# A change to a kernel

A Trainium2 kernel in Tile. Each change is traced through the code before it is run; then its result is given, and at the end why.

## The reference

~~~python
import numpy as np
import jax
import jax.numpy as jnp
def _softmax(x, axis=-1):
    return jax.nn.softmax(x, axis=axis)
def _gelu(x):
    return jax.nn.gelu(x, approximate=True)
def _silu(x):
    return jax.nn.silu(x)
def _sigmoid(x):
    return jax.nn.sigmoid(x)
def _layernorm(x, axis=-1, eps=1e-05):
    m = jnp.mean(x, axis=axis, keepdims=True)
    v = jnp.var(x, axis=axis, keepdims=True)
    return (x - m) / jnp.sqrt(v + eps)
def _scatter_add(tgt, idx, src, axis=0):
    return tgt.at[idx].add(src)
def _segment_sum(src, seg, n):
    return jax.ops.segment_sum(src, seg, n)
kernel_name = 'mk_gnn_preln_d1_gnn_r16_510f3c'
def setup_inputs(seed: int=0):
    np.random.seed(seed)
    _w = jnp.asarray
    def _rec_inputs():
        import jax
        import jax.numpy as jnp
        _gk = jax.random.key(seed)
        x = -0.000202 + 1 * jax.random.normal(jax.random.fold_in(_gk, 1), (6250, 128), jnp.float32)
        _s = jax.random.randint(jax.random.fold_in(_gk, 2), (100000,), 0, 6250, jnp.int32)
        _d = jax.random.randint(jax.random.fold_in(_gk, 3), (100000,), 0, 6250, jnp.int32)
        _loop = jnp.arange(6250, dtype=jnp.int32)
        src = jnp.concatenate([_s, _d, _loop])
        dst = jnp.concatenate([_d, _s, _loop])
        _o = jnp.argsort(dst, stable=True)
        src = src[_o]
        dst = dst[_o]
        return (x, src, dst)
    x, src, dst = _rec_inputs()
    def _L0_gnn_setup():
        import jax, jax.numpy as jnp
        import numpy as np
        N = 3125
        E = 50000
        IN_C, HID_C, OUT_C = (128, 256, 128)
        EPS = 1e-05
        def _lin_params(key, out_f, in_f, bias=True):
            kw, kb = jax.random.split(key)
            bound = 1.0 / np.sqrt(in_f)
            W = jax.random.uniform(kw, (out_f, in_f), jnp.float32, -bound, bound)
            if bias:
                b = jax.random.uniform(kb, (out_f,), jnp.float32, -bound, bound)
                return (W, b)
            return (W, None)
        def _mean_agg(x, src, dst, n):
            msg_sum = jax.ops.segment_sum(x[src], dst, num_segments=n)
            cnt = jax.ops.segment_sum(jnp.ones((src.shape[0], 1), x.dtype), dst, num_segments=n)
            return msg_sum / jnp.maximum(cnt, 1.0)
        def _sage_conv(x, src, dst, Wl, bl, Wr):
            agg = _mean_agg(x, src, dst, x.shape[0])
            out = agg @ Wl.T + bl + x @ Wr.T
            return out
        def _batch_norm(x, gamma, beta):
            mu = jnp.mean(x, axis=0)
            var = jnp.mean(jnp.square(x - mu), axis=0)
            return (x - mu) * jax.lax.rsqrt(var + EPS) * gamma + beta
        key = jax.random.key(seed)
        ks = jax.random.split(key, 12)
        x = jax.random.normal(ks[0], (N, IN_C), jnp.float32)
        edge_index = jax.random.randint(ks[1], (2, E), 0, N, dtype=jnp.int64)
        Wl0, bl0 = _lin_params(ks[2], HID_C, IN_C)
        Wr0, _ = _lin_params(ks[3], HID_C, IN_C, bias=False)
        Wl1, bl1 = _lin_params(ks[4], HID_C, HID_C)
        Wr1, _ = _lin_params(ks[5], HID_C, HID_C, bias=False)
        Wl2, bl2 = _lin_params(ks[6], OUT_C, HID_C)
        Wr2, _ = _lin_params(ks[7], OUT_C, HID_C, bias=False)
        gamma0 = jnp.ones((HID_C,), jnp.float32)
        beta0 = jnp.zeros((HID_C,), jnp.float32)
        gamma1 = jnp.ones((HID_C,), jnp.float32)
        beta1 = jnp.zeros((HID_C,), jnp.float32)
        return {'x': x, 'edge_index': edge_index, 'Wl0': Wl0, 'bl0': bl0, 'Wr0': Wr0, 'gamma0': gamma0, 'beta0': beta0, 'Wl1': Wl1, 'bl1': bl1, 'Wr1': Wr1, 'gamma1': gamma1, 'beta1': beta1, 'Wl2': Wl2, 'bl2': bl2, 'Wr2': Wr2}
    _L0_gnn_all = _L0_gnn_setup()
    _L0_gnn_in = {k: v for k, v in _L0_gnn_all.items() if k in ('Wl0', 'bl0', 'Wr0', 'gamma0', 'beta0', 'Wl1', 'bl1', 'Wr1', 'gamma1', 'beta1', 'Wl2', 'bl2', 'Wr2')}
    del _L0_gnn_all
    return {'x': x, 'src': src, 'dst': dst, 'L0_gnn_Wl0': _L0_gnn_in['Wl0'], 'L0_gnn_bl0': _L0_gnn_in['bl0'], 'L0_gnn_Wr0': _L0_gnn_in['Wr0'], 'L0_gnn_gamma0': _L0_gnn_in['gamma0'], 'L0_gnn_beta0': _L0_gnn_in['beta0'], 'L0_gnn_Wl1': _L0_gnn_in['Wl1'], 'L0_gnn_bl1': _L0_gnn_in['bl1'], 'L0_gnn_Wr1': _L0_gnn_in['Wr1'], 'L0_gnn_gamma1': _L0_gnn_in['gamma1'], 'L0_gnn_beta1': _L0_gnn_in['beta1'], 'L0_gnn_Wl2': _L0_gnn_in['Wl2'], 'L0_gnn_bl2': _L0_gnn_in['bl2'], 'L0_gnn_Wr2': _L0_gnn_in['Wr2']}
def reference(x, src, dst, L0_gnn_Wl0, L0_gnn_bl0, L0_gnn_Wr0, L0_gnn_gamma0, L0_gnn_beta0, L0_gnn_Wl1, L0_gnn_bl1, L0_gnn_Wr1, L0_gnn_gamma1, L0_gnn_beta1, L0_gnn_Wl2, L0_gnn_bl2, L0_gnn_Wr2):
    import jax
    import jax.numpy as jnp
    def _L0_gnn_ref(x, edge_index, Wl0, bl0, Wr0, gamma0, beta0, Wl1, bl1, Wr1, gamma1, beta1, Wl2, bl2, Wr2):
        import jax, jax.numpy as jnp
        import numpy as np
        N = 3125
        E = 50000
        IN_C, HID_C, OUT_C = (128, 256, 128)
        EPS = 1e-05
        def _lin_params(key, out_f, in_f, bias=True):
            kw, kb = jax.random.split(key)
            bound = 1.0 / np.sqrt(in_f)
            W = jax.random.uniform(kw, (out_f, in_f), jnp.float32, -bound, bound)
            if bias:
                b = jax.random.uniform(kb, (out_f,), jnp.float32, -bound, bound)
                return (W, b)
            return (W, None)
        def _mean_agg(x, src, dst, n):
            msg_sum = jax.ops.segment_sum(x[src], dst, num_segments=n)
            cnt = jax.ops.segment_sum(jnp.ones((src.shape[0], 1), x.dtype), dst, num_segments=n)
            return msg_sum / jnp.maximum(cnt, 1.0)
        def _sage_conv(x, src, dst, Wl, bl, Wr):
            agg = _mean_agg(x, src, dst, x.shape[0])
            out = agg @ Wl.T + bl + x @ Wr.T
            return out
        def _batch_norm(x, gamma, beta):
            mu = jnp.mean(x, axis=0)
            var = jnp.mean(jnp.square(x - mu), axis=0)
            return (x - mu) * jax.lax.rsqrt(var + EPS) * gamma + beta
        src, dst = (edge_index[0], edge_index[1])
        h = _sage_conv(x, src, dst, Wl0, bl0, Wr0)
        h = jax.nn.relu(_batch_norm(h, gamma0, beta0))
        h = _sage_conv(h, src, dst, Wl1, bl1, Wr1)
        h = jax.nn.relu(_batch_norm(h, gamma1, beta1))
        h = _sage_conv(h, src, dst, Wl2, bl2, Wr2)
        return jax.nn.log_softmax(h, axis=-1)
    edge_index = jnp.stack([src, dst])
    h = jnp.maximum(_layernorm(x, axis=-1), 0.0)
    x = x + _L0_gnn_ref(h, edge_index, L0_gnn_Wl0, L0_gnn_bl0, L0_gnn_Wr0, L0_gnn_gamma0, L0_gnn_beta0, L0_gnn_Wl1, L0_gnn_bl1, L0_gnn_Wr1, L0_gnn_gamma1, L0_gnn_beta1, L0_gnn_Wl2, L0_gnn_bl2, L0_gnn_Wr2)
    return x
_drawn_inputs = setup_inputs
def setup_inputs(seed=0):
    import zlib
    import numpy as np
    out = dict(_drawn_inputs(seed))
    spreads = {'L0_gnn_gamma0': (1.0, 0.6),
     'L0_gnn_beta0': (0.0, 0.8),
     'L0_gnn_gamma1': (1.0, 0.6),
     'L0_gnn_beta1': (0.0, 0.8)}
    factors = {'L0_gnn_Wl0': 3.239,
     'L0_gnn_bl0': 8.0,
     'L0_gnn_Wl1': 3.851,
     'L0_gnn_bl1': 8.0,
     'L0_gnn_bl2': 8.0}
    for name, (base, spread) in spreads.items():
        noise = np.random.default_rng([zlib.crc32(name.encode()), seed]).standard_normal(out[name].shape)
        drawn = base * np.exp(spread * noise) if base else spread * noise
        out[name] = jnp.asarray(drawn.astype(out[name].dtype))
    for name, factor in factors.items():
        out[name] = (out[name] * factor).astype(out[name].dtype)
    return out
~~~

## The kernel

This version passes the check below. Parts that the changes do not touch are left out, as marked.

~~~python
from contextlib import ExitStack
import concourse.bass as bass
import concourse.tile as tile
from concourse import mybir
from concourse.masks import make_identity
from concourse._compat import with_exitstack
F32 = mybir.dt.float32
I32 = mybir.dt.int32
AF = mybir.ActivationFunctionType
ALU = mybir.AluOpType
AX = mybir.AxisListType
PSUM = bass.MemoryType.PSUM
DRAM = bass.MemoryType.DRAM
P = 128
N = 6250
E = 206250
NB = (N + P - 1) // P
NP = NB * P
TAIL = N - (NB - 1) * P
EP, EC = 125, 1650
CPG = 2
GE = CPG * P
NG = (E + NB * (GE - 1)) // GE
NCH = NG * CPG
EMPTY = 255
LB = 14
EPS = 1e-5
# ... lines 28 to 34 stand in the diff
    src,
    dst,
    wl0,
    wr0,
    wl1,
    wr1,
    w2,
    bl0,
    bl1,
    bl2,
    gamma0,
    beta0,
    gamma1,
    beta1,
    out,
):
    nc = tc.nc
    const = ctx.enter_context(tc.tile_pool(name="const", bufs=1))
    dram = ctx.enter_context(tc.tile_pool(name="dram", bufs=1, space=DRAM))
    ps_tr = ctx.enter_context(tc.tile_pool(name="ps_tr", bufs=2, space=PSUM))
    ps_lin = ctx.enter_context(tc.tile_pool(name="ps_lin", bufs=3, space=PSUM))
    ps_agg = ctx.enter_context(tc.tile_pool(name="ps_agg", bufs=3, space=PSUM))
    slots = dram.tile([P * NCH, 1], I32, name="slots")
    table0 = dram.tile([NP, 128], F32, name="table0")
    table1 = dram.tile([NP, 256], F32, name="table1")
    table2 = dram.tile([NP, 128], F32, name="table2")
    slots_pc = slots.rearrange("(p c) o -> p (c o)", p=P)
    ident = const.tile([P, P], F32, name="ident")
    make_identity(nc, ident)
    ones = const.tile([P, P], F32, name="ones")
    nc.vector.memset(ones, 1.0)
    iota_i = const.tile([P, P], I32, name="iota_i")
    nc.gpsimd.iota(iota_i, pattern=[[1, P]], base=0, channel_multiplier=0)
    iota = const.tile([P, P], F32, name="iota")
    nc.vector.tensor_copy(iota, iota_i)
    part_i = const.tile([P, 1], I32, name="part_i")
    nc.gpsimd.iota(part_i, pattern=[[0, 1]], base=0, channel_multiplier=1)
    part = const.tile([P, 1], F32, name="part")
    nc.vector.tensor_copy(part, part_i)
    before = const.tile([P, P], F32, name="before")
    nc.vector.tensor_scalar(before, iota, part, None, op0=ALU.is_gt)
    idx = const.tile([P, NCH], I32, name="idx")
    words = const.tile([P, NCH], I32, name="words")
    lo = const.tile([P, NCH], F32, name="lo")
    gbin = const.tile([1, NG], I32, name="gbin")
    rcnt = const.tile([P, NB], F32, name="rcnt")
    x_sb = const.tile([P, NB, 128], F32, name="x_sb")
    hT = const.tile([P, 2, NP], F32, name="hT")
    wl0_sb = const.tile([P, 256], F32, name="wl0_sb")
    wr0_sb = const.tile([P, 256], F32, name="wr0_sb")
    wl1_sb = const.tile([P, 2, 256], F32, name="wl1_sb")
    wr1_sb = const.tile([P, 2, 256], F32, name="wr1_sb")
    w2_sb = const.tile([P, 2, 256], F32, name="w2_sb")
    vec = {}
    for name, ap in (("bl0", bl0), ("bl1", bl1), ("gamma0", gamma0), ("beta0", beta0),
                     ("gamma1", gamma1), ("beta1", beta1)):
        vec[name] = const.tile([P, 2], F32, name=f"v_{name}")
    bl2_b = const.tile([P, 128], F32, name="bl2_b")
    def load_rest():
        nc.sync.dma_start(x_sb[:, :NB - 1, :], x[:(NB - 1) * P, :].rearrange("(b p) f -> p b f", p=P))
        nc.vector.memset(x_sb[:, NB - 1, :], 0.0)
        nc.sync.dma_start(x_sb[:TAIL, NB - 1, :], x[(NB - 1) * P:, :])
        nc.scalar.dma_start(wl0_sb, wl0)
        nc.scalar.dma_start(wr0_sb, wr0)
        nc.scalar.dma_start(wl1_sb, wl1.rearrange("(k p) o -> p k o", p=P))
        nc.scalar.dma_start(wr1_sb, wr1.rearrange("(k p) o -> p k o", p=P))
        nc.scalar.dma_start(w2_sb, w2.rearrange("(k p) o -> p k o", p=P))
        for name, ap in (("bl0", bl0), ("bl1", bl1), ("gamma0", gamma0), ("beta0", beta0),
                         ("gamma1", gamma1), ("beta1", beta1)):
            nc.scalar.dma_start(vec[name], ap)
        nc.scalar.dma_start(bl2_b, bl2.to_broadcast([P, 128]))
    with tc.tile_pool(name="edges", bufs=1) as ep, tc.tile_pool(name="edges2", bufs=2) as ep2:
        dst_i = ep.tile([EP, EC], I32, name="dst_i")
        src_i = ep.tile([EP, EC], I32, name="src_i")
        nc.sync.dma_start(dst_i, dst)
        nc.sync.dma_start(src_i, src)
        load_rest()
        nc.gpsimd.memset(words, EMPTY)
        nc.sync.dma_start(slots_pc, words)
        hi_i = ep.tile([EP, EC], I32, name="hi_i")
        hi = ep.tile([EP, EC], F32, name="hi")
        nc.vector.tensor_scalar(hi_i, dst_i, 7, None, op0=ALU.logical_shift_right)
        nc.vector.tensor_copy(hi, hi_i)
        nc.vector.tensor_scalar(dst_i, dst_i, 127, None, op0=ALU.bitwise_and)
        nc.vector.tensor_scalar(src_i, src_i, 8, None, op0=ALU.logical_shift_left)
        nc.vector.tensor_tensor(src_i, src_i, dst_i, op=ALU.bitwise_or)
        cnt = ep.tile([EP, NB], F32, name="cnt")
        for b in range(NB):
            eq = ep2.tile([EP, EC], F32, name="eq")
            nc.vector.tensor_scalar(eq, hi, float(b), None, op0=ALU.is_equal, op1=ALU.add,
                                    accum_out=cnt[:, b:b + 1])
# ... lines 126 to 129 left out
        pl = ps_lin.tile([P, 512], F32, name="lin")
# ... lines 131 to 134 left out
        base = ep.tile([P, NB], F32, name="base")
# ... lines 136 to 157 left out
        nc.vector.scalar_tensor_tensor(slot, slot, float(NCH), hi_i, op0=ALU.mult, op1=ALU.add)
# ... lines 159 to 167 left out
        nc.gpsimd.iota(g_i, pattern=[[1, NG]], base=0, channel_multiplier=0)
# ... lines 169 to 173 left out
    with tc.tile_pool(name="ln", bufs=1) as lp, tc.tile_pool(name="ln3", bufs=3) as lp3:
        stats = lp.tile([P, NB, 6], F32, name="stats")
        mv = lp.tile([P, NB, 2], F32, name="mv")
        rstd = lp.tile([P, NB], F32, name="rstd")
# ... lines 178 to 183 left out
        for b0 in range(0, NB, 4):
# ... lines 185 to 192 left out
            pt = ps_tr.tile([P, 512], F32, name="tr")
# ... lines 194 to 200 left out
    work = ctx.enter_context(tc.tile_pool(name="work", bufs=2))
    ohp = ctx.enter_context(tc.tile_pool(name="ohp", bufs=8))
    def aggregate(table, f, rows, fw, acc, ahead):
        nc.vector.memset(acc, 0.0)
        pend = []
        bins = {}
        def finish(g, oh, r):
            pa = ps_agg.tile([P, 512], F32, name="agg")
            for k in range(CPG):
                nc.tensor.matmul(pa[:, :fw], oh[:, k, :], r[:, k, :fw], start=(k == 0), stop=(k == CPG - 1))
            if g not in bins:
                _, vals = nc.values_load_multi_w_load_instructions(
                    gbin[0:1, g:g + LB], engines=[mybir.EngineType.DVE], min_val=0, max_val=NB - 1,
                    skip_runtime_bounds_check_because="a count of at most NB - 1 comparisons that hold")
                bins.update(zip(range(g, g + LB), vals))
            to = acc[:, bass.ds(bins.pop(g) * fw, fw)]
            nc.vector.tensor_add(to, to, pa[:, :fw])
        for g in range(NG):
            r = rows(g)
            for k in range(CPG):
                c = g * CPG + k
                nc.gpsimd.indirect_dma_start(
                    out=r[:, k, :f], out_offset=None, in_=table,
                    in_offset=bass.IndirectOffsetOnAxis(ap=idx[:, c:c + 1], axis=0))
            oh = ohp.tile([P, CPG, P], F32, name="oh")
            nc.vector.tensor_tensor(
                oh, iota.unsqueeze(1).to_broadcast([P, CPG, P]),
                lo[:, g * CPG:(g + 1) * CPG].unsqueeze(2).to_broadcast([P, CPG, P]), op=ALU.is_equal)
            pend.append((g, oh, r))
            if len(pend) > ahead:
                finish(*pend.pop(0))
        for p in pend:
            finish(*p)
    def linear(aggs, wl, wr, hin, bias, stats):
        nk = len(hin)
        for ci, c0 in enumerate(range(0, NP, CW)):
            w = min(CW, NP - c0)
            aT = work.tile([P, 2, CW], F32, name="aT")
            for k in range(nk):
                pt = ps_tr.tile([P, 512], F32, name="tr")
                for i in range(w // P):
                    nc.tensor.transpose(pt[:, i * P:(i + 1) * P], aggs(c0 // P + i, k), ident)
                nc.scalar.copy(aT[:, k, :w], pt[:, :w])
            got = []
            for o in range(2):
                pl = ps_lin.tile([P, 512], F32, name="lin")
                for k in range(nk):
                    nc.tensor.matmul(pl[:, :w], wl[k][:, o * P:(o + 1) * P], aT[:, k, :w],
                                     start=(k == 0), stop=False)
                for k in range(nk):
                    nc.tensor.matmul(pl[:, :w], wr[k][:, o * P:(o + 1) * P], hT[:, hin[k], c0:c0 + w],
                                     start=False, stop=(k == nk - 1))
                got.append(pl)
            v = min(w, N - c0)
            for o in range(2):
                nc.scalar.activation(hT[:, o, c0:c0 + w], got[o][:, :w], AF.Identity, bias=bias[:, o:o + 1])
                nc.vector.bn_stats(stats[:, o, ci, :], hT[:, o, c0:c0 + v])
    def norm_factors(stats, gamma):
        mv = work.tile([P, 2, 2], F32, name="bmv")
        sc = work.tile([P, 2], F32, name="bsc")
        for o in range(2):
            nc.vector.bn_aggr(mv[:, o, :], stats[:, o].rearrange("p c s -> p (c s)"))
        nc.vector.tensor_scalar(sc, mv[:, :, 1], EPS, None, op0=ALU.add)
        nc.scalar.activation(sc, sc, AF.Sqrt)
        nc.vector.reciprocal(sc, sc)
        nc.vector.tensor_mul(sc, sc, gamma)
        return mv, sc
    def norm(c0, w, mv, sc, beta):
        for o in range(2):
            h = hT[:, o, c0:c0 + w]
            nc.vector.tensor_scalar(h, h, mv[:, o, 0:1], sc[:, o:o + 1], op0=ALU.subtract, op1=ALU.mult)
            nc.scalar.activation(h, h, AF.Relu, bias=beta[:, o:o + 1])
    nchunk = (NP + CW - 1) // CW
    stats0 = const.tile([P, 2, nchunk, 6], F32, name="stats0")
    stats1 = const.tile([P, 2, nchunk, 6], F32, name="stats1")
    with tc.tile_pool(name="l0", bufs=1) as l0:
        acc = l0.tile([P, NB * 129], F32, name="acc0")
        ring = [l0.tile([P, CPG, 129], F32, name=f"ring{i}") for i in range(8)]
        for r in ring:
            nc.vector.memset(r[:, :, 128:129], 1.0)
        aggregate(table0, 128, lambda g: ring[g % len(ring)], 129, acc, 5)
        a3 = acc.rearrange("p (b f) -> p b f", f=129)
        nc.vector.tensor_scalar(rcnt, a3[:, :, 128], 1.0, None, op0=ALU.max)
        nc.vector.reciprocal(rcnt, rcnt)
        nc.vector.tensor_mul(a3[:, :, :128], a3[:, :, :128], rcnt.unsqueeze(2).to_broadcast([P, NB, 128]))
        linear(lambda b, k: a3[:, b, :128], [wl0_sb], [wr0_sb], [1], vec["bl0"], stats0)
    mv, sc = norm_factors(stats0, vec["gamma0"])
    for c0 in range(0, NP, CW):
        w = min(CW, NP - c0)
        norm(c0, w, mv, sc, vec["beta0"])
        st = work.tile([P, CW // P, 256], F32, name="st")
        for i in range(w // P):
            pt = ps_tr.tile([P, 512], F32, name="tr")
            for o in range(2):
                nc.tensor.transpose(pt[:, o * P:(o + 1) * P], hT[:, o, c0 + i * P:c0 + (i + 1) * P], ident)
            nc.scalar.copy(st[:, i, :], pt[:, :256])
        nc.sync.dma_start(table1[c0:c0 + w, :].rearrange("(b p) f -> p b f", p=P), st[:, :w // P, :])
    with tc.tile_pool(name="l1", bufs=1) as l1, tc.tile_pool(name="l1r", bufs=7) as l1r:
        acc = l1.tile([P, NB * 256], F32, name="acc1")
        aggregate(table1, 256, lambda g: l1r.tile([P, CPG, 256], F32, name="rows1"), 256, acc, 5)
        a3 = acc.rearrange("p (b f) -> p b f", f=256)
        nc.vector.tensor_mul(a3, a3, rcnt.unsqueeze(2).to_broadcast([P, NB, 256]))
        linear(lambda b, k: a3[:, b, k * P:(k + 1) * P], [wl1_sb[:, 0], wl1_sb[:, 1]],
               [wr1_sb[:, 0], wr1_sb[:, 1]], [0, 1], vec["bl1"], stats1)
    with tc.tile_pool(name="l2", bufs=1) as l2, tc.tile_pool(name="l2r", bufs=8) as l2r, \
            tc.tile_pool(name="fin", bufs=2) as fin:
        own = l2.tile([P, NB, 128], F32, name="own")
        mv, sc = norm_factors(stats1, vec["gamma1"])
        for c0 in range(0, NP, CW):
            w = min(CW, NP - c0)
            norm(c0, w, mv, sc, vec["beta1"])
            st = work.tile([P, CW // P, 256], F32, name="st")
            for i in range(w // P):
                pl = ps_lin.tile([P, 512], F32, name="lin")
                for k in range(2):
                    nc.tensor.matmul(pl[:, :256], hT[:, k, c0 + i * P:c0 + (i + 1) * P], w2_sb[:, k, :],
                                     start=(k == 0), stop=(k == 1))
                nc.scalar.copy(st[:, i, :128], pl[:, :128])
                nc.vector.tensor_add(own[:, c0 // P + i, :], pl[:, 128:256], bl2_b)
            nc.sync.dma_start(table2[c0:c0 + w, :].rearrange("(b p) f -> p b f", p=P), st[:, :w // P, :128])
        acc = l2.tile([P, NB * 128], F32, name="acc2")
        aggregate(table2, 128, lambda g: l2r.tile([P, CPG, 128], F32, name="rows2"), 128, acc, 5)
        a3 = acc.rearrange("p (b f) -> p b f", f=128)
        nb = 7
        for b0 in range(0, NB, nb):
            s = slice(b0, b0 + nb)
            full = [P, nb, 128]
            v = a3[:, s, :]
            nc.vector.tensor_mul(v, v, rcnt[:, s].unsqueeze(2).to_broadcast(full))
            nc.vector.tensor_add(v, v, own[:, s, :])
            m = fin.tile([P, nb], F32, name="m")
            nc.vector.tensor_reduce(m, v, AX.X, ALU.max)
            nc.vector.tensor_sub(v, v, m.unsqueeze(2).to_broadcast(full))
            e = fin.tile(full, F32, name="e")
            nc.scalar.activation(e, v, AF.Exp)
            l = fin.tile([P, nb], F32, name="l")
            nc.vector.tensor_reduce(l, e, AX.X, ALU.add)
            nc.scalar.activation(l, l, AF.Ln)
            nc.vector.tensor_sub(v, v, l.unsqueeze(2).to_broadcast(full))
            o = fin.tile(full, F32, name="o")
            nc.vector.tensor_add(o, v, x_sb[:, s, :])
            whole = min(nb, NB - 1 - b0)
# ... lines 343 to 348 stand in the diff
    from concourse.bass_utils import run_bass_kernel_spmd
    a = {k.replace("L0_gnn_", ""): np.asarray(v) for k, v in inputs.items()}
    def halves(v):
# ... lines 352 to 359 stand in the diff
        "wr1": a["Wr1"].T,
        "w2": np.concatenate([a["Wl2"].T, a["Wr2"].T], axis=1),
        "bl0": halves(a["bl0"]),
        "bl1": halves(a["bl1"]),
        "bl2": a["bl2"].reshape(1, 128),
        "gamma0": halves(a["gamma0"]),
        "beta0": halves(a["beta0"]),
        "gamma1": halves(a["gamma1"]),
# ... lines 368 to 380 stand in the diff
~~~

## The check

Each version is built for the chip and then run in the instruction-level simulator with its race detector on. The run must end, and the outputs must be finite and agree with the reference within bounds. A version can fail by a data race, a semaphore race, a deadlock, NaN or inf, wrong values, a read of memory that it has not written, or a refusal by the build. The simulator fills memory that was never written with NaN and refuses most reads of bytes that still belong to an earlier tile. Tile gives a tile its slot at its first write; tiles of one tag take their slots in the order in which the code first writes them, while other ready work may be reordered; a deadlock over slots is found when the kernel is built.

## Change 1, to the kernel above

~~~diff
--- before.py
+++ after.py
@@ -28,7 +28,7 @@
 CW = 512
 assert EP * EC == E and NG % LB == 0
 @with_exitstack
-def gnn_kernel(
+def general_kernel(
     ctx: ExitStack,
     tc: tile.TileContext,
     x,
@@ -343,6 +343,450 @@
             nc.sync.dma_start(out[b0 * P:(b0 + whole) * P, :].rearrange("(b p) f -> p b f", p=P), o[:, :whole, :])
             if whole < nb:
                 nc.sync.dma_start(out[(NB - 1) * P:, :], o[:TAIL, whole, :])
+BF16 = mybir.dt.bfloat16
+F32R = mybir.dt.float32r
+HB = 7
+TILES = [(0, 256)] + [(256 + CW * i, CW) for i in range(11)] + [(256 + CW * 11, 384)]
+assert TILES[-1][0] + TILES[-1][1] == NP and NB % HB == 0
+NT = len(TILES)
+NPC = 25
+WS = 128
+WSTEP = 16
+NW = (E - WS) // WSTEP + 1
+SR = 375
+NS = E // SR
+PB = 8
+HI = 2 * NB
+BATCHES = [(0, 1), (1, 2), (3, 4), (7, 6), (13, 6), (19, 6)]
+def load_weights(nc, const, a):
+    w = {}
+    for name, shape in (("wl0", [P, 256]), ("wr0", [P, 256])):
+        w[name] = const.tile(shape, F32, name=f"f_{name}")
+        nc.scalar.dma_start(w[name], a[name])
+    for name in ("wl1", "wr1", "w2"):
+        w[name] = const.tile([P, 2, 256], F32, name=f"f_{name}")
+        nc.scalar.dma_start(w[name], a[name].rearrange("(k p) o -> p k o", p=P))
+    for name in ("bl0", "bl1", "gamma0", "beta0", "gamma1", "beta1"):
+        w[name] = const.tile([P, 2], F32, name=f"f_{name}")
+        nc.scalar.dma_start(w[name], a[name])
+    w["bl2"] = const.tile([P, 128], F32, name="f_bl2")
+    nc.scalar.dma_start(w["bl2"], a["bl2"].to_broadcast([P, 128]))
+    return w
+def interleave(*streams):
+    order = []
+    for k, s in enumerate(streams):
+        order += [((i + 0.5) / len(s), k, f) for i, f in enumerate(s)]
+    for _, _, f in sorted(order, key=lambda o: o[:2]):
+        f()
+@with_exitstack
+def dense_kernel(ctx: ExitStack, tc: tile.TileContext, a, flag):
+    nc = tc.nc
+    x, src, dst, out = a["x"], a["src"], a["dst"], a["out"]
+    const = ctx.enter_context(tc.tile_pool(name="fconst", bufs=1))
+    dram = ctx.enter_context(tc.tile_pool(name="fdram", bufs=1, space=DRAM))
+    misc = ctx.enter_context(tc.tile_pool(name="misc", bufs=2, space=PSUM))
+    io = ctx.enter_context(tc.tile_pool(name="io", bufs=2))
+    packed = dram.tile([E, 1], I32, name="packed")
+    windows = dram.tile([NW + 1, WS], I32, name="windows")
+    h0_d = dram.tile([P, NP], F32, name="h0_d")
+    rc_d = dram.tile([NPC, 256], F32, name="rc_d")
+    adj_d = [dram.tile([P, NB * w], BF16, name=f"adj_d{t}") for t, (_, w) in enumerate(TILES)]
+    raw_d = [[dram.tile([P, 2, w], F32, name=f"raw{n}_d{t}") for t, (_, w) in enumerate(TILES)] for n in range(2)]
+    hn_d = [dram.tile([P, 2, w], F32, name=f"hn_d{t}") for t, (_, w) in enumerate(TILES)]
+    p01 = ExitStack()
+    early = p01.enter_context(tc.tile_pool(name="early", bufs=1))
+    samp_i = early.tile([1, NS], I32, name="samp_i")
+    nc.scalar.dma_start(samp_i, dst.rearrange("(r c) -> c r", c=SR)[0:1, :])
+    ident = const.tile([P, P], F32, name="f_ident")
+    make_identity(nc, ident)
+    ident_b = const.tile([P, P], BF16, name="f_ident_b")
+    nc.vector.tensor_copy(ident_b, ident)
+    ones = const.tile([P, P], F32, name="f_ones")
+    nc.vector.memset(ones, 1.0)
+    d0 = const.tile([P, NPC], F32, name="d0")
+    lo_iota = const.tile([P, 128, 4], BF16, name="lo_iota")
+    col_iota = const.tile([P, NB, 16, 2], BF16, name="col_iota")
+    cnt = const.tile([P, 2, NPC], F32, name="cnt")
+    stats = [const.tile([P, 2, NT, 6], F32, name=f"f_stats{n}") for n in range(2)]
+    key = p01.enter_context(tc.tile_pool(name="key", bufs=1))
+    lo_key = key.tile([P, NPC * P], BF16, name="lo_key")
+    col_key = key.tile([P, NPC * P], BF16, name="col_key")
+    x0p = p01.enter_context(tc.tile_pool(name="x0p", bufs=1))
+    x0 = x0p.tile([P, NB, 3, 128], BF16, name="x0")
+    ohp = p01.enter_context(tc.tile_pool(name="f_ohp", bufs=2))
+    sc = ExitStack()
+    pack = sc.enter_context(tc.tile_pool(name="pack", bufs=1))
+    s2 = sc.enter_context(tc.tile_pool(name="s2", bufs=2))
+    s3 = sc.enter_context(tc.tile_pool(name="s3", bufs=3))
+    dst_i = pack.tile([EP, EC], I32, name="f_dst_i")
+    src_i = pack.tile([EP, EC], I32, name="f_src_i")
+    nc.sync.dma_start(dst_i, dst.rearrange("(p c) -> p c", p=EP))
+    nc.sync.dma_start(src_i, src.rearrange("(p c) -> p c", p=EP))
+    nc.vector.tensor_scalar(dst_i, dst_i, 13, None, op0=ALU.logical_shift_left)
+    nc.vector.tensor_tensor(dst_i, dst_i, src_i, op=ALU.bitwise_or)
+    nc.sync.dma_start(packed.rearrange("(p c) o -> p (c o)", p=EP), dst_i)
+    head = NW // 16
+    pk = packed[0:WS, 0:1]
+    nc.sync.dma_start(
+        windows[:16 * head, :].rearrange("(a b) c -> a b c", a=16),
+        bass.AP(pk.tensor, pk.offset, [[WSTEP * head, 16], [WSTEP, head], [1, WS]]))
+    if NW > 16 * head:
+        nc.scalar.dma_start(
+            windows[16 * head:NW, :], bass.AP(pk.tensor, pk.offset + WSTEP * 16 * head, [[WSTEP, NW - 16 * head], [1, WS]]))
+    nc.scalar.dma_start(windows[NW:, :], bass.AP(pk.tensor, pk.offset + E - WS, [[WS, 1], [1, WS]]))
+    it = pack.tile([P, NB * 32], I32, name="f_it")
+    nc.gpsimd.iota(it[:, :NPC], pattern=[[256, NPC]], base=0, channel_multiplier=2)
+    nc.vector.tensor_copy(d0, it[:, :NPC])
+    it2 = pack.tile([P, NB * 32], I32, name="f_it2")
+    nc.gpsimd.iota(it2[:, :512], pattern=[[1, 128], [0, 4]], base=0, channel_multiplier=0)
+    nc.vector.tensor_copy(lo_iota.rearrange("p a b -> p (a b)"), it2[:, :512])
+    nc.gpsimd.iota(it, pattern=[[1, NB], [0, 16], [NB, 2]], base=0, channel_multiplier=0)
+    nc.vector.tensor_copy(col_iota.rearrange("p a b c -> p (a b c)"), it)
+    samp_f = early.tile([1, NS], F32, name="samp_f")
+    nc.vector.tensor_copy(samp_f, samp_i)
+    samp = early.tile([P, NS], F32, name="samp")
+    half = NS // 2
+    for i in range(2):
+        ps = misc.tile([P, 512], F32, name="m")
+        nc.tensor.matmul(ps[:, :half], ones[0:1, :], samp_f[:, i * half:(i + 1) * half], start=True, stop=True)
+        nc.vector.tensor_copy(samp[:, i * half:(i + 1) * half], ps[:, :half])
+    c1 = early.tile([P, NPC], F32, name="c1")
+    r_i = early.tile([P, NPC], I32, name="r_i")
+    c2 = early.tile([P, NPC], F32, name="c2")
+    row_i = early.tile([P, NPC], I32, name="row_i")
+    dst_rows = dst.rearrange("(r c) -> r c", c=SR)
+    def find(q0, n):
+        s = slice(q0, q0 + n)
+        for q in range(q0, q0 + n):
+            junk = s2.tile([P, NS], F32, name="junk")
+            nc.vector.tensor_scalar(junk, samp, d0[:, q:q + 1], None, op0=ALU.is_lt, op1=ALU.add, accum_out=c1[:, q:q + 1])
+        nc.vector.tensor_scalar(r_i[:, s], c1[:, s], -1.0, 0.0, op0=ALU.add, op1=ALU.max)
+        for q in range(q0, q0 + n):
+            g = s3.tile([P, SR], I32, name="g")
+            nc.gpsimd.indirect_dma_start(out=g, out_offset=None, in_=dst_rows,
+                                         in_offset=bass.IndirectOffsetOnAxis(ap=r_i[:, q:q + 1], axis=0))
+            junk = s2.tile([P, SR], F32, name="junk2")
+            nc.vector.tensor_scalar(junk, g, d0[:, q:q + 1], None, op0=ALU.is_lt, op1=ALU.add, accum_out=c2[:, q:q + 1])
+        nc.vector.scalar_tensor_tensor(row_i[:, s], r_i[:, s], float(SR), c2[:, s], op0=ALU.mult, op1=ALU.add)
+        nc.vector.tensor_scalar(row_i[:, s], row_i[:, s], WSTEP.bit_length() - 1, None, op0=ALU.logical_shift_right)
+        nc.vector.tensor_scalar(row_i[:, s], row_i[:, s], float(NW), None, op0=ALU.min)
+    def keys(q0, n):
+        win = s2.tile([P, n, WS], I32, name="win")
+        for i in range(n):
+            nc.gpsimd.indirect_dma_start(out=win[:, i, :], out_offset=None, in_=windows,
+                                         in_offset=bass.IndirectOffsetOnAxis(ap=row_i[:, q0 + i:q0 + i + 1], axis=0))
+        t_i = s2.tile([P, n, WS], I32, name="t_i")
+        dl = s2.tile([P, n, WS], F32, name="dl")
+        nc.vector.tensor_scalar(t_i, win, 13, None, op0=ALU.logical_shift_right)
+        for i in range(n):
+            q = q0 + i
+            nc.vector.tensor_scalar(dl[:, i, :], t_i[:, i, :], d0[:, q:q + 1], None, op0=ALU.subtract)
+            for k in range(2):
+                junk = s2.tile([P, WS], F32, name="junk3")
+                nc.vector.tensor_scalar(junk, dl[:, i, :], float(k), None, op0=ALU.is_equal, op1=ALU.add,
+                                        accum_out=cnt[:, k, q:q + 1])
+        nc.vector.tensor_scalar(t_i, win, 7, 63, op0=ALU.logical_shift_right, op1=ALU.bitwise_and)
+        nc.vector.tensor_scalar(win, win, 127, None, op0=ALU.bitwise_and)
+        kb = s2.tile([P, n, 2, WS], BF16, name="kb")
+        nc.vector.scalar_tensor_tensor(kb[:, :, 1, :], dl, float(NB), t_i, op0=ALU.mult, op1=ALU.add)
+        nc.scalar.copy(kb[:, :, 0, :], win)
+        for i0 in range(0, n, 4):
+            m = min(4, n - i0)
+            pt = misc.tile([P, 2, 4, P], BF16, name="m")
+            for i in range(m):
+                for k in range(2):
+                    nc.tensor.transpose(pt[:, k, i, :], kb[:, i0 + i, k, :], ident_b)
+            c = (q0 + i0) * P
+            nc.scalar.copy(lo_key[:, c:c + m * P], pt[:, 0, :m, :].rearrange("p a b -> p (a b)"))
+            nc.scalar.copy(col_key[:, c:c + m * P], pt[:, 1, :m, :].rearrange("p a b -> p (a b)"))
+        pt = misc.tile([P, 512], F32, name="m")
+        for k in range(2):
+            nc.tensor.transpose(pt[:n, k * P:(k + 1) * P], cnt[:, k, q0:q0 + n], ident)
+        rc = s2.tile([8, P, 2], F32, name="f_rc")
+        for k in range(2):
+            nc.vector.tensor_scalar(rc[:n, :, k], pt[:n, k * P:(k + 1) * P], 1.0, None, op0=ALU.max)
+        nc.vector.reciprocal(rc[:n], rc[:n])
+        nc.sync.dma_start(rc_d[q0:q0 + n, :].rearrange("q (p k) -> q p k", k=2), rc[:n])
+    find(*BATCHES[0])
+    find(*BATCHES[1])
+    keys(*BATCHES[0])
+    w = load_weights(nc, const, a)
+    GB = 7
+    for b0 in range(0, NB, GB):
+        xt = s2.tile([P, GB, 128], F32, name="xt")
+        whole = min(GB, NB - 1 - b0)
+        nc.sync.dma_start(xt[:, :whole, :], x[b0 * P:(b0 + whole) * P, :].rearrange("(b p) f -> p b f", p=P))
+        if whole < GB:
+            nc.vector.memset(xt[:, whole, :], 0.0)
+            nc.sync.dma_start(xt[:TAIL, whole, :], x[(NB - 1) * P:, :])
+        st = s2.tile([P, GB, 6], F32, name="st")
+        mv = s2.tile([P, GB, 2], F32, name="mv")
+        rstd = s2.tile([P, GB], F32, name="rstd")
+        for i in range(GB):
+            nc.vector.bn_stats(st[:, i, :], xt[:, i, :])
+            nc.vector.bn_aggr(mv[:, i, :], st[:, i, :])
+        nc.vector.tensor_scalar(rstd, mv[:, :, 1], EPS, None, op0=ALU.add)
+        nc.scalar.activation(rstd, rstd, AF.Sqrt)
+        nc.vector.reciprocal(rstd, rstd)
+        for i in range(GB):
+            nc.vector.tensor_scalar(xt[:, i, :], xt[:, i, :], mv[:, i, 0:1], rstd[:, i:i + 1],
+                                    op0=ALU.subtract, op1=ALU.mult)
+        nc.scalar.activation(xt, xt, AF.Relu)
+        for i0 in range(0, GB, 4):
+            m = min(4, GB - i0)
+            pt = misc.tile([P, 512], F32, name="m")
+            for i in range(m):
+                nc.tensor.transpose(pt[:, i * P:(i + 1) * P], xt[:, i0 + i, :], ident)
+            ht = s2.tile([P, 512], F32, name="ht")
+            nc.scalar.copy(ht[:, :m * P], pt[:, :m * P])
+            nc.sync.dma_start(h0_d[:, (b0 + i0) * P:(b0 + i0 + m) * P], ht[:, :m * P])
+        part = [x0[:, b0:b0 + GB, k, :] for k in range(3)]
+        nc.scalar.copy(part[0], xt)
+        nc.vector.tensor_sub(xt, xt, part[0])
+        nc.scalar.copy(part[1], xt)
+        nc.vector.tensor_sub(part[2], xt, part[1])
+    keys(*BATCHES[1])
+    for b in BATCHES[2:]:
+        find(*b)
+        keys(*b)
+    sc.close()
+    ps = ExitStack()
+    build_ps = ps.enter_context(tc.tile_pool(name="build_ps", bufs=2, space=PSUM))
+    agg_ps = ps.enter_context(tc.tile_pool(name="agg_ps", bufs=2, space=PSUM))
+    adj_pools = [ps.enter_context(tc.tile_pool(name=f"adj{i}", bufs=1)) for i in range(2)]
+    l0 = ps.enter_context(tc.tile_pool(name="f_l0", bufs=2))
+    adj = {}
+    def build(t):
+        c0, wd = TILES[t]
+        at = adj[t] = adj_pools[(t + 1) % 2].tile([P, NB, CW], BF16, name="adj")
+        steps = []
+        for g in range(wd // 32):
+            p0 = c0 // 2 + 16 * g
+            oh = {}
+            def one_hots(p0=p0, oh=oh):
+                ck = ohp.tile([P, 16, 2], BF16, name="ck")
+                nc.vector.tensor_copy(ck, col_key[:, p0:p0 + 16].unsqueeze(2).to_broadcast([P, 16, 2]))
+                lo = oh["lo"] = ohp.tile([P, 4, 128, 4], BF16, name="lo_oh")
+                nc.vector.tensor_tensor(
+                    lo, lo_iota.unsqueeze(1).to_broadcast([P, 4, 128, 4]),
+                    lo_key[:, p0:p0 + 16].rearrange("p (g n) -> p g n", n=4).unsqueeze(2).to_broadcast([P, 4, 128, 4]),
+                    op=ALU.is_equal)
+                col = oh["col"] = ohp.tile([P, NB, 32], BF16, name="col_oh")
+                nc.vector.tensor_tensor(
+                    col, col_iota.rearrange("p h a b -> p h (a b)"),
+                    ck.rearrange("p a b -> p (a b)").unsqueeze(1).to_broadcast([P, NB, 32]), op=ALU.is_equal)
+            def products(j, g=g, oh=oh):
+                if j == 0:
+                    one_hots(oh=oh)
+                pb = build_ps.tile([P, 2, 512], F32, name="pb")
+                for i in range(PB):
+                    n = j * PB + i
+                    k = 2 * (i % 4)
+                    nc.tensor.matmul(
+                        pb[:, i // 4, :NB * 8].rearrange("p (h d) -> p h d", d=8)[:, :, k:k + 2],
+                        oh["lo"][:, n // 4, :, n % 4], oh["col"][:, :, 2 * n:2 * n + 2], start=True, stop=True)
+                d = 32 * g + 16 * j
+                nc.scalar.copy(at[:, :, d:d + 16].rearrange("p h (b d) -> p b h d", b=2),
+                               pb[:, :, :NB * 8].rearrange("p b (h d) -> p b h d", d=8))
+            steps += [lambda j=j, f=products: f(j) for j in range(2)]
+        def store():
+            for h0 in range(0, NB, HB):
+                nc.sync.dma_start(adj_d[t].rearrange("p (h d) -> p h d", d=wd)[:, h0:h0 + HB, :], at[:, h0:h0 + HB, :wd])
+        return steps + [store]
+    def linear(t, agg, wl, wr, hin, bias, n, raw):
+        c0, wd = TILES[t]
+        v = min(wd, N - c0)
+        nk = len(wl)
+        steps = []
+        def half_of(o):
+            pl = misc.tile([P, 512], F32, name="m")
+            for k in range(nk):
+                nc.tensor.matmul(pl[:, :wd], wr[k][:, o * P:(o + 1) * P], hin[k], start=(k == 0), stop=False)
+            for k in range(nk):
+                nc.tensor.matmul(pl[:, :wd], wl[k][:, o * P:(o + 1) * P], agg[k], start=False, stop=(k == nk - 1))
+            nc.scalar.activation(raw[:, o, :wd], pl[:, :wd], AF.Identity, bias=bias[:, o:o + 1])
+            nc.vector.bn_stats(stats[n][:, o, t, :], raw[:, o, :v])
+            if o == 1:
+                nc.sync.dma_start(raw_d[n][t], raw[:, :, :wd])
+        return [lambda o=o: half_of(o) for o in range(2)]
+    def load_rc(t, pool):
+        c0, wd = TILES[t]
+        rc = pool.tile([P, CW], F32, name="rcb")
+        nc.sync.dma_start(rc[:, :wd], rc_d.rearrange("a b -> (a b)")[c0:c0 + wd].partition_broadcast(P))
+        return rc
+    for f in build(0):
+        f()
+    after = []
+    for t in range(NT):
+        c0, wd = TILES[t]
+        at = adj.pop(t)
+        pa = agg_ps.tile([P, 512], F32, name="pa")
+        def dense(h, pa=pa, at=at, wd=wd):
+            for k in range(3):
+                nc.tensor.matmul(pa[:, :wd], x0[:, h, k, :], at[:, h, :wd],
+                                 start=(h == 0 and k == 0), stop=(h == NB - 1 and k == 2))
+        steps = [lambda h=h, f=dense: f(h) for h in range(NB)]
+        for i, f in enumerate(after):
+            steps.insert(8 + 8 * i, f)
+        if t + 1 < NT:
+            interleave(steps, build(t + 1))
+        else:
+            for f in steps:
+                f()
+        rc = load_rc(t, l0)
+        hin = l0.tile([P, CW], F32, name="hin")
+        nc.sync.dma_start(hin[:, :wd], h0_d[:, c0:c0 + wd])
+        ag = l0.tile([P, CW], F32, name="ag")
+        nc.vector.tensor_mul(ag[:, :wd], pa[:, :wd], rc[:, :wd])
+        raw = io.tile([P, 2, CW], F32, name="raw")
+        after = linear(t, [ag[:, :wd]], [w["wl0"]], [w["wr0"]], [hin[:, :wd]], w["bl0"], 0, raw)
+    for f in after:
+        f()
+    ps.close()
+    p01.close()
+    tot = const.tile([P, 1], F32, name="tot")
+    nc.vector.tensor_reduce(tot, cnt.rearrange("p k q -> p (k q)"), AX.X, ALU.add)
+    pt = misc.tile([P, 512], F32, name="m")
+    nc.tensor.matmul(pt[:, :1], ones, tot, start=True, stop=True)
+    nc.vector.tensor_scalar(flag, pt[0:1, 0:1], float(E), None, op0=ALU.is_equal)
+    def norm_factors(n, gamma):
+        mv = const.tile([P, 2, 2], F32, name=f"f_bmv{n}")
+        s = const.tile([P, 2], F32, name=f"f_bsc{n}")
+        for o in range(2):
+            nc.vector.bn_aggr(mv[:, o, :], stats[n][:, o].rearrange("p c s -> p (c s)"))
+        nc.vector.tensor_scalar(s, mv[:, :, 1], EPS, None, op0=ALU.add)
+        nc.scalar.activation(s, s, AF.Sqrt)
+        nc.vector.reciprocal(s, s)
+        nc.vector.tensor_mul(s, s, gamma)
+        return mv, s
+    def normed(t, n, factors, beta, pool):
+        c0, wd = TILES[t]
+        mv, s = factors
+        hn = pool.tile([P, 2, CW], F32, name="hn")
+        nc.scalar.dma_start(hn[:, :, :wd], raw_d[n][t])
+        for o in range(2):
+            nc.vector.tensor_scalar(hn[:, o, :wd], hn[:, o, :wd], mv[:, o, 0:1], s[:, o:o + 1],
+                                    op0=ALU.subtract, op1=ALU.mult)
+            nc.scalar.activation(hn[:, o, :wd], hn[:, o, :wd], AF.Relu, bias=beta[:, o:o + 1])
+        return hn
+    def aggregate(t, table, fw, pools, extra):
+        c0, wd = TILES[t]
+        abf, af, acc = pools
+        nf = fw // P
+        pa = [acc.tile([P, 512], F32, name=f"pa{f}") for f in range(nf)]
+        for ci, h0 in enumerate(range(0, NB, HB)):
+            ab = abf.tile([P, HB * CW], BF16, name="ab")
+            nc.sync.dma_start(ab[:, :HB * wd], adj_d[t][:, h0 * wd:(h0 + HB) * wd])
+            ar = af.tile([P, HB * CW], F32R, name="ar")
+            nc.vector.tensor_copy(ar[:, :HB * wd], ab[:, :HB * wd])
+            for i in range(HB):
+                h = h0 + i
+                for f in range(nf):
+                    for k in range(2):
+                        nc.tensor.matmul(pa[f][:, :wd], table[:, h, k, f * P:(f + 1) * P], ar[:, i * wd:(i + 1) * wd],
+                                         start=(h == 0 and k == 0), stop=(h == NB - 1 and k == 1))
+            if ci < len(extra):
+                extra[ci]()
+        return pa
+    with tc.tile_pool(name="x1p", bufs=1) as x1p, tc.tile_pool(name="abf1", bufs=3) as abf, \
+            tc.tile_pool(name="af1", bufs=2) as af, tc.tile_pool(name="f_l1", bufs=2) as l1, \
+            tc.tile_pool(name="acc1", bufs=2, space=PSUM) as acc:
+        x1 = x1p.tile([P, NB, 2, 256], F32R, name="x1")
+        factors = norm_factors(0, w["gamma0"])
+        for t, (c0, wd) in enumerate(TILES):
+            hn = normed(t, 0, factors, w["beta0"], l1)
+            nc.scalar.dma_start(hn_d[t], hn[:, :, :wd])
+            for i0 in range(0, wd // P, 2):
+                m = min(2, wd // P - i0)
+                b = c0 // P + i0
+                pt = misc.tile([P, 2, 256], F32, name="m")
+                for i in range(m):
+                    for o in range(2):
+                        nc.tensor.transpose(pt[:, i, o * P:(o + 1) * P], hn[:, o, (i0 + i) * P:(i0 + i + 1) * P], ident)
+                nc.scalar.copy(x1[:, b:b + m, 0, :], pt[:, :m, :])
+                nc.vector.tensor_sub(x1[:, b:b + m, 1, :], pt[:, :m, :], x1[:, b:b + m, 0, :])
+        after = []
+        for t, (c0, wd) in enumerate(TILES):
+            pa = aggregate(t, x1, 256, (abf, af, acc), [lambda: None] + after)
+            rc = load_rc(t, l1)
+            hin = l1.tile([P, 2, CW], F32, name="hn")
+            nc.scalar.dma_start(hin[:, :, :wd], hn_d[t])
+            ag = l1.tile([P, 2, CW], F32, name="ag")
+            for f in range(2):
+                nc.vector.tensor_mul(ag[:, f, :wd], pa[f][:, :wd], rc[:, :wd])
+            raw = io.tile([P, 2, CW], F32, name="raw")
+            after = linear(t, [ag[:, f, :wd] for f in range(2)], [w["wl1"][:, k] for k in range(2)],
+                           [w["wr1"][:, k] for k in range(2)], [hin[:, k, :wd] for k in range(2)], w["bl1"], 1, raw)
+        for f in after:
+            f()
+    with tc.tile_pool(name="x2p", bufs=1) as x2p, tc.tile_pool(name="abf2", bufs=4) as abf, \
+            tc.tile_pool(name="af2", bufs=3) as af, tc.tile_pool(name="f_l2", bufs=2) as l2, \
+            tc.tile_pool(name="acc2", bufs=2, space=PSUM) as acc:
+        x2 = x2p.tile([P, NB, 2, 128], F32R, name="x2")
+        own = x2p.tile([P, NB, 128], F32, name="f_own")
+        factors = norm_factors(1, w["gamma1"])
+        for t, (c0, wd) in enumerate(TILES):
+            hn = normed(t, 1, factors, w["beta1"], l2)
+            for i0 in range(0, wd // P, 2):
+                m = min(2, wd // P - i0)
+                b = c0 // P + i0
+                pt = misc.tile([P, 2, 256], F32, name="m")
+                for i in range(m):
+                    for k in range(2):
+                        nc.tensor.matmul(pt[:, i, :], hn[:, k, (i0 + i) * P:(i0 + i + 1) * P], w["w2"][:, k, :],
+                                         start=(k == 0), stop=(k == 1))
+                nc.scalar.copy(x2[:, b:b + m, 0, :], pt[:, :m, :128])
+                nc.vector.tensor_sub(x2[:, b:b + m, 1, :], pt[:, :m, :128], x2[:, b:b + m, 0, :])
+                nc.vector.tensor_add(own[:, b:b + m, :], pt[:, :m, 128:], w["bl2"].unsqueeze(1).to_broadcast([P, m, 128]))
+        def finish(t, ag):
+            c0, wd = TILES[t]
+            nb, b = wd // P, c0 // P
+            full = [P, nb, 128]
+            xt = l2.tile([P, 4, 128], F32, name="xt")
+            whole = min(nb, NB - 1 - b)
+            nc.scalar.dma_start(xt[:, :whole, :], x[b * P:(b + whole) * P, :].rearrange("(b p) f -> p b f", p=P))
+            if whole < nb:
+                nc.vector.memset(xt[:, whole, :], 0.0)
+                nc.scalar.dma_start(xt[:TAIL, whole, :], x[(NB - 1) * P:, :])
+            pt = misc.tile([P, 4, 128], F32, name="m")
+            for i in range(nb):
+                nc.tensor.transpose(pt[:, i, :], ag[:, i * P:(i + 1) * P], ident)
+            v = l2.tile([P, 4, 128], F32, name="v")
+            v = v[:, :nb, :]
+            nc.vector.tensor_add(v, pt[:, :nb, :], own[:, b:b + nb, :])
+            m = l2.tile([P, 4], F32, name="mx")
+            nc.vector.tensor_reduce(m[:, :nb], v, AX.X, ALU.max)
+            nc.vector.tensor_sub(v, v, m[:, :nb].unsqueeze(2).to_broadcast(full))
+            e = l2.tile([P, 4, 128], F32, name="e")
+            nc.scalar.activation(e[:, :nb, :], v, AF.Exp)
+            l = l2.tile([P, 4], F32, name="ls")
+            nc.vector.tensor_reduce(l[:, :nb], e[:, :nb, :], AX.X, ALU.add)
+            nc.scalar.activation(l[:, :nb], l[:, :nb], AF.Ln)
+            nc.vector.tensor_sub(v, v, l[:, :nb].unsqueeze(2).to_broadcast(full))
+            nc.vector.tensor_add(xt[:, :nb, :], v, xt[:, :nb, :])
+            if whole:
+                nc.scalar.dma_start(out[b * P:(b + whole) * P, :].rearrange("(b p) f -> p b f", p=P), xt[:, :whole, :])
+            if whole < nb:
+                nc.scalar.dma_start(out[(NB - 1) * P:, :], xt[:TAIL, whole, :])
+        after = []
+        for t, (c0, wd) in enumerate(TILES):
+            pa = aggregate(t, x2, 128, (abf, af, acc), [lambda: None] + after)
+            rc = load_rc(t, l2)
+            ag = l2.tile([P, CW], F32, name="ag")
+            nc.vector.tensor_mul(ag[:, :wd], pa[0][:, :wd], rc[:, :wd])
+            after = [lambda t=t, ag=ag: finish(t, ag)]
+        for f in after:
+            f()
+@with_exitstack
+def gnn_kernel(ctx: ExitStack, tc: tile.TileContext, a):
+    nc = tc.nc
+    top = ctx.enter_context(tc.tile_pool(name="top", bufs=1))
+    flag = top.tile([1, 1], I32, name="flag")
+    dense_kernel(tc, a, flag)
+    found = nc.values_load(flag, min_val=0, max_val=1, skip_runtime_bounds_check_because="the result of a comparison")
+    with tc.If(found == 0):
+        b = {**a, "src": a["src"].rearrange("(p c) -> p c", p=EP), "dst": a["dst"].rearrange("(p c) -> p c", p=EP)}
+        general_kernel(tc, **b)
 def kernel(**inputs):
     import numpy as np
     import concourse.bacc as bacc
@@ -352,8 +796,8 @@
         return np.ascontiguousarray(v.reshape(2, P).T)
     arrays = {
         "x": a["x"],
-        "src": a["src"].reshape(EP, EC),
-        "dst": a["dst"].reshape(EP, EC),
+        "src": a["src"],
+        "dst": a["dst"],
         "wl0": a["Wl0"].T,
         "wr0": a["Wr0"].T,
         "wl1": a["Wl1"].T,
@@ -368,13 +812,13 @@
         "beta1": halves(a["beta1"]),
     }
     nc = bacc.Bacc("TRN2", target_bir_lowering=False, num_devices=1)
-    ins, args = {}, []
+    ins, args = {}, {}
     for name, v in arrays.items():
         v = np.ascontiguousarray(v)
         ins[f"in_{name}"] = v
-        args.append(nc.dram_tensor(f"in_{name}", v.shape, mybir.dt.from_np(v.dtype), kind="ExternalInput").ap())
-    args.append(nc.dram_tensor("out_h", (N, 128), F32, kind="ExternalOutput").ap())
+        args[name] = nc.dram_tensor(f"in_{name}", v.shape, mybir.dt.from_np(v.dtype), kind="ExternalInput").ap()
+    args["out"] = nc.dram_tensor("out_h", (N, 128), F32, kind="ExternalOutput").ap()
     with tile.TileContext(nc) as tc:
-        gnn_kernel(tc, *args)
+        gnn_kernel(tc, args)
     r = run_bass_kernel_spmd(nc, [ins], core_ids=[0])
     return r.results[0]["out_h"]
~~~

### Trace

1. Hunks in order.
 - The old `gnn_kernel` is renamed `general_kernel`.
 - `dense_kernel` is added. It packs edges into DRAM `packed`/`windows`. `find`/`keys` fill `lo_key`, `col_key`, `cnt`, `rc_d`. A LayerNorm fills `x0` and `h0_d`.
 - `build(t)` makes adjacency tiles `adj` (two one-buffer pools) through `build_ps`. The layer 0 loop uses `agg_ps`, and layers 1 and 2 use the `acc` pools. `flag` is computed.
 - A new `gnn_kernel` runs the dense path, then `general_kernel` under `tc.If(found == 0)`.
 - The host passes `src`/`dst` flat and a dict of arguments.

2. PSUM banks. `misc` has tag "m" with 2 buffers, each at most 2 KiB: `[P, 2, 4, P]` bf16 is 2048 bytes. `build_ps` has `[P, 2, 512]` F32, two banks, twice: 4. `agg_ps`: 2. Total 8 of 8. After `ps.close()`, layer 1 has misc 2 plus `pa0`,`pa1` at 2 each: 6. `dense_kernel` returns before `general_kernel` opens its 2 + 3 + 3. The banks fit.

3. SBUF, layer 0, bytes per partition.
 - Constants: weights 8192, vectors 192, bl2 512, identities 768, ones 512, d0 128, lo_iota 1024, col_iota 3136, cnt 224, stats 1280, later small tiles 160: 16128.
 - `io`: 8192. `early`: 3 x 2208 + 4 x 128 = 7136. `key`: 12800. `x0`: 49 x 3 x 128 x 2 = 37632. `f_ohp`: 2 x (64 + 4096 + 3136) = 14592.
 - `adj`: 2 x 50176 = 100352. `f_l0`: 2 x 6144 = 12288. `top`: 32.
 - The sum is 209152. The Trainium skill's SBUF page gives about 208 KiB usable, so about 3,700 remain. Layer 1 adds 100352 + 21504 + 28672 + 20480 to 24352, which is 195360; layer 2 is near 200100. Both fit.

4. Does the window search find each pair's edges? `d0` for column q, partition p is 256q + 2p. `c1` counts the row heads below `d0`; `r_i` = max(c1 - 1, 0); `c2` counts inside that 375-wide row, so r*375 + c2 is the first position. Shifted right by 4, it names a window starting at most 15 edges early. NW = 12883; `head` = 805 covers rows 0 to 12879, the second DMA covers 12880 to 12882, and the third writes row 12883 starting at 206122. The clamp to NW covers every position from 206128 on. All rows are written before any gather uses them.

5. Which path gives the output? `flag` is 1 when the sum of `cnt` equals E. A pair of nodes has about 66 edges with a deviation near 8; with the 15 lead-in edges, a loss needs more than 113 edges, almost 6 deviations, over 3125 pairs. The seeded data should therefore give flag 1, `general_kernel` is skipped, and the dense values stand. `cnt` comes from `keys`, so it does not depend on `build`.

6. Key values: `dl` * 49 + (src >> 7). For dl 0 or 1 this is 0 to 97, exact in bf16. For dl = -1 it is -49 to -1, and for dl of 2 or more it is at least 98. `col_iota` holds h + 49b, so foreign edges match nothing. The batches (0,1),(1,2),(3,4),(7,6),(13,6),(19,6) cover columns 0 to 24, and node 256q + 2p + k matches the flat order of `rc_d`.

7. `build(t)`, first trip: t = 0, c0 = 0, wd = 256, so g runs 0 to 7 and `p0 = c0 // 2 + 16 * g` is 0, 16, ..., 112. Each trip defines `def one_hots(p0=p0, oh=oh)` and `def products(j, g=g, oh=oh)`, and appends `lambda j=j, f=products: f(j)`. Nothing runs until `build` has returned its list; execution comes in `for f in build(0): f()`.
 Is the name `one_hots` inside `products` the one of its own trip? `products` binds `g` and `oh` as defaults, but not `one_hots`. That name is a free variable of `build`, rebound on each trip, and holds the g = 7 function when the list runs.
 The call is `one_hots(oh=oh)`: it passes the right dictionary, so `oh["lo"]` and `oh["col"]` exist for each group, but leaves `p0` to its default, 112 on the last function.

8. Following the numbers. Step g = 0, j = 0 reads `col_key[:, 112:128]` and `lo_key[:, 112:128]` instead of 0:16. The result is copied to `at[:, :, d:d + 16]` with d = 32g + 16j, since `products` has its own g. Columns 0 to 31 of `at` thus receive the adjacency of destinations 224 to 255. So do g = 1, 3 and every other group; only g = 7 is right. For t = 1, c0 = 256, wd = 512, the last p0 is 128 + 240 = 368: 16 groups all hold destinations 736 to 767. For t = 12, wd = 384, 12 groups repeat p0 = 2944 + 176 = 3120, destinations 6240 to 6271, of which only 6240 to 6249 have edges. No later line rewrites these columns.

9. The effect: `dense` multiplies `x0` by this `at`, so `pa` holds sums over the wrong neighbours, scaled by `rc` of the right nodes. `adj_d` stores the same copy for layers 1 and 2. The values stay finite: counts times finite features, every column of `at[:, :, :wd]` written, and `rc` the reciprocal of at least 1. Most rows aggregate another node's neighbourhood, far beyond rounding.

10. Could something fail earlier? Each `start=True` product in `pb` is a single matmul at its own columns. The PSUM page says a `first_mm` clears bits, not data, so earlier columns in the bank survive. `adj_pools[(t + 1) % 2]` reuses a slot only after tile t - 2's reads, which precede in code order. `store` comes last in its list. The hand-built `bass.AP(pk.tensor, ...)` keeps the tensor of `packed`; whether the builder follows it is not stated, and no race can be claimed from the printed lines.

11. Weighing. The late-bound `one_hots` is certain on every schedule and touches nearly all destinations; the count check cannot see it, since `cnt` is taken before `build`. Space, banks and window coverage close with numbers. The forecast is a run that ends, with finite outputs that differ from the reference.

Verdict before the run: it gives wrong values (chance of passing: 4 in 100).

### Result

The version gave wrong values.

~~~text
output 0 (6250, 128): relative error 1.211e-01 (under 2e-2 is asked for); farthest at (4012, 105): -9.131818771362305 for -1.504931926727295
~~~

## Trying a fix

Step 7 of the trace found this fault: `products` looks up `one_hots` late, so its `p0` is the last group's. The relative error of 1.211e-01 against 2e-2, with -9.13 for -1.50 at (4012, 105), fits step 9's wrong neighbourhoods. The function must be bound per trip.

~~~diff
--- before.py
+++ after.py
@@ -576,7 +576,7 @@
                     col, col_iota.rearrange("p h a b -> p h (a b)"),
                     ck.rearrange("p a b -> p (a b)").unsqueeze(1).to_broadcast([P, NB, 32]), op=ALU.is_equal)
-            def products(j, g=g, oh=oh):
+            def products(j, g=g, oh=oh, one_hots=one_hots):
                 if j == 0:
-                    one_hots(oh=oh)
+                    one_hots()
                 pb = build_ps.tile([P, 2, 512], F32, name="pb")
                 for i in range(PB):
~~~

Each `products` now keeps its own trip's `one_hots`, whose defaults hold that trip's `p0` and `oh`, so every group of 32 columns gets its own destinations. Tiles, shapes, engines and instruction counts stay the same, and the failing run already ended without a race. The other deferred functions bind `t`, `pa`, `at`, `ag` and `h`, or close over names of one call. What remains is a second value error hidden by the first, such as rounding of the split features. Chance of passing: 93 in 100.

The patched version passed the check.

The run confirms the cause in the simulator: with each group's own slices the outputs agree with the reference, and no second fault shows. The patched version was not run on a chip. The patch cures the fault and gives up no part of the change and no overlap. Its two changed lines were tested only together. The printed code shows no other place with this slip: `dense`, `half_of` and `finish` bind what changes per trip or belong to one call.

## Why change 1 failed

The deciding rule is Python's, visible in the code: a free name in a nested function is looked up when the function runs, while a default is fixed when it is defined. Before the change, deferred work was kept in `pend` as plain tuples passed to one `finish`, so no name could be rebound under it. The wrong slices were built into the program, so a chip would compute the same wrong sums; not run there.

The trace in hindsight. The forecast was right. Steps 7 and 8 decided it: the free name `one_hots` and the default 112, traced through tiles 0, 1 and 12. The values 368 and 3120 recount, as do destinations 736 to 767 and 6240 to 6271, and the byte sum of 209152 in step 3.

Step 5 rested on an estimate of the degree spread, not on a computed count; the wrong values fit its claim that the dense path gives the output, since `general_kernel` keeps the body of the kernel that passed. Step 10 left open whether the builder follows the hand-built `bass.AP(pk.tensor, ...)`; the patched version, with the same access, passed the check with its race detector on.

To carry over. When a loop defines nested functions that may run after a later trip has rebound a name they use, check every free name in each, including the names of sibling functions, and see which defaults a call leaves in place.
